# A change to a kernel

A Trainium2 kernel in raw Bass. Each change is traced through the code before it is run; then its result is given, and at the end why.

## The inputs

The reference program's inputs, by name, type and shape:

~~~text
L0_attn_x: float32 [2, 1024, 256]
L0_attn_q_kernel: float32 [256, 2048]
L0_attn_k_kernel: float32 [256, 512]
L0_attn_v_kernel: float32 [256, 512]
L0_attn_out_kernel: float32 [2048, 256]
L0_ffn_weight: float32 [256, 256]
L0_ffn_bias: float32 [256]
L1_attn_W_c: float32 [256, 64]
L1_attn_W_cp: float32 [256, 192]
L1_attn_W_qc: float32 [192, 2048]
L1_attn_W_qr: float32 [192, 1024]
L1_attn_W_kc: float32 [64, 2048]
L1_attn_W_kr: float32 [256, 64]
L1_attn_W_v: float32 [64, 2048]
L1_attn_W_o: float32 [2048, 256]
L1_attn_W_idx: float32 [256, 1024]
L1_attn_W_gate: float32 [256, 8]
L1_attn_W_sq: float32 [128, 128]
L1_attn_W_sk: float32 [128, 128]
L1_attn_W_sv: float32 [128, 128]
L1_attn_W_iout: float32 [128, 256]
L1_ffn_W_r: float32 [8, 256]
L1_ffn_b_r: float32 [8]
L1_ffn_W1: float32 [1024, 256]
L1_ffn_b1: float32 [1024]
L1_ffn_W2: float32 [256, 1024]
L1_ffn_b2: float32 [256]
L1_ffn_A1: float32 [8, 8, 256]
L1_ffn_B1: float32 [8, 1024, 8]
L1_ffn_A2: float32 [8, 8, 1024]
L1_ffn_B2: float32 [8, 256, 8]
L2_attn_wq: float32 [256, 256]
L2_attn_bq: float32 [256]
L2_attn_wk: float32 [256, 256]
L2_attn_bk: float32 [256]
L2_attn_wv: float32 [256, 256]
L2_attn_bv: float32 [256]
L2_attn_wo: float32 [256, 256]
L2_attn_bo: float32 [256]
L2_ffn_gate_w: float32 [256, 8]
L2_ffn_w1: float32 [8, 256, 128]
L2_ffn_b1: float32 [8, 128]
L2_ffn_w2: float32 [8, 128, 256]
L2_ffn_b2: float32 [8, 256]
L2_ffn_shared_w1: float32 [256, 256]
L2_ffn_shared_b1: float32 [256]
L2_ffn_shared_w2: float32 [256, 256]
L2_ffn_shared_b2: float32 [256]
L3_attn_Wqk: float32 [256, 256]
L3_attn_bqk: float32 [256]
L3_attn_Wv: float32 [256, 256]
L3_attn_bv: float32 [256]
L3_attn_Wu: float32 [256, 256]
L3_attn_bu: float32 [256]
L3_attn_Wo: float32 [256, 256]
L3_attn_bo: float32 [256]
L3_attn_ln_g: float32 [256]
L3_attn_ln_b: float32 [256]
L3_ffn_weight: float32 [256, 256]
L3_ffn_rram_variation: float32 [256, 256]
~~~

## The kernel

This version passes the check below. Parts that the changes do not touch are left out, as marked.

~~~python
from contextlib import ExitStack
import numpy as np
import concourse.bass as bass
from concourse import mybir
F32 = mybir.dt.float32
BF16 = mybir.dt.bfloat16
U32 = mybir.dt.uint32
ACT = mybir.ActivationFunctionType
ALU = mybir.AluOpType
AX = mybir.AxisListType
P = 128
NB, SEQ, D = 2, 1024, 256
# ... lines 13 to 16 left out
BLOCKS = NB * SEQ // BLK
# ... lines 18 to 26 left out
class Steps:
# ... lines 28 to 35 left out
    def then(self, ins):
        self.hold(self.mark(ins))
# ... lines 38 to 60 left out
        return self.named[name]
    def __getitem__(self, name):
        return self.named[name]
    def ps(self, name, shape, dt=F32):
        return self.stack.enter_context(self.nc.psum_tensor(f"{self.tag}_{name}", shape, dt))
    def sem(self, name):
        self.sems.append(self.nc.alloc_semaphore(f"{self.tag}_{name}"))
        return self.sems[-1]
    def block(self):
        return self.nc.Block()
def norm_phase(nc, G, tag, load=None, keep=None, ternary=None):
    with Phase(nc, tag) as ph:
        stats = ph.sb("stats", [P, 2, TPB, 6])
        mv = ph.sb("mv", [P, BLOCKS * TPB, 2])
        veps = ph.sb("veps", [P, BLOCKS * TPB])
        neg_mean = ph.sb("neg_mean", [P, BLOCKS * TPB])
        rstd = ph.sb("rstd", [P, BLOCKS * TPB])
        shift = ph.sb("shift", [P, BLOCKS * TPB])
        xn = None if keep is not None else ph.sb("xn", [P, 2, TPB, D])
        low = ph.sb("low", [P, TPB, D]) if ternary else None
        turned = [ph.ps(f"turned{j}", [P, KC, BLK]) for j in range(2)]
        agg_done = ph.sem("agg_done")
        var_ready = ph.sem("var_ready")
        rstd_ready = ph.sem("rstd_ready")
        xn_ready = ph.sem("xn_ready")
        last_ready = ph.sem("last_ready")
        tern_ready = ph.sem("tern_ready")
        turn_done = ph.sem("turn_done")
        out_act = ph.sem("out_act")
        out_dve = ph.sem("out_dve")
        dve_steps = ph.sem("dve_steps")
        x_flat = G.x[:].rearrange("p b i d -> p (b i) d")
        xnT_flat = G.xnT[:].rearrange("p k b t -> p k (b t)")
        keep_flat = keep[:].rearrange("p b i d -> p (b i) d") if keep is not None else None
        threshold, scale = ternary if ternary else (0.0, 1.0)
        from_dve = 1
        first, G.loading = G.loading, False
        def rows(n):
            return slice(n * TPB, (n + 1) * TPB)
        def normal(n, j):
            return keep_flat[:, n * TPB + j] if keep is not None else xn[:, n % 2, j]
        with ph.block() as block:
            if load:
                @block.sync
                def _(sp):
                    load(sp)
            @block.gpsimd
            def _(pool):
                for n in range(BLOCKS):
                    pool.wait_ge(var_ready, 2 * n + 2)
                    nc.gpsimd.tensor_tensor(rstd[:, rows(n)], veps[:, rows(n)], G.minus_half[:], ALU.pow)\
                        .then_inc(rstd_ready, 1)
                    pool.wait_ge(rstd_ready, 2 * n + 1)
                    nc.gpsimd.tensor_tensor(shift[:, rows(n)], neg_mean[:, rows(n)], rstd[:, rows(n)], ALU.mult)\
                        .then_inc(rstd_ready, 1)
            @block.vector
            def _(dve):
                steps = Steps(dve, dve_steps)
                def empty(n):
                    dve.wait_ge(turn_done, n + 1)
                    for k in range(from_dve, KC):
                        ins = nc.vector.tensor_scalar(xnT_flat[:, k, n * BLK:(n + 1) * BLK], turned[n % 2][:, k], scale, None, ALU.mult)
                    ins.then_inc(out_dve, 1)
                def normalise(n):
                    at = n * TPB + TPB - 1
                    dve.wait_ge(rstd_ready, 2 * n + 1)
                    if n >= 2:
                        dve.wait_ge(turn_done, n - 1)
                    nc.vector.tensor_scalar(normal(n, TPB - 1), x_flat[:, at], mv[:, at, 0:1], rstd[:, at:at + 1],
                                            ALU.subtract, ALU.mult).then_inc(last_ready, 1)
                for n in range(BLOCKS):
                    if first:
                        dve.wait_ge(G.x_in[n], 16)
                    for j in range(TPB):
                        s = steps.mark(nc.vector.bn_stats(stats[:, n % 2, j], x_flat[:, n * TPB + j]))
                    steps.hold(s)
                    for j in range(TPB):
                        nc.vector.bn_aggr(mv[:, n * TPB + j], stats[:, n % 2, j]).then_inc(agg_done, 1)
                    dve.wait_ge(agg_done, (n + 1) * TPB)
                    nc.vector.tensor_scalar(veps[:, rows(n)], mv[:, rows(n), 1], EPS, None, ALU.add).then_inc(var_ready, 1)
# ... lines 141 to 152 stand in the diff
            @block.tensor
            def _(pe):
                for n in range(BLOCKS):
                    pe.wait_ge(tern_ready if ternary else xn_ready, n + 1)
                    if not ternary:
                        pe.wait_ge(last_ready, n + 1)
                    if n >= 2:
                        pe.wait_ge(out_act, n - 1)
                        pe.wait_ge(out_dve, n - 1)
                    for k in range(KC):
                        for j in range(TPB):
                            ins = nc.tensor.transpose(turned[n % 2][:, k, j * P:(j + 1) * P],
                                                      normal(n, j)[:, k * P:(k + 1) * P], G.ident[:])
                    ins.then_inc(turn_done, 1)
            @block.scalar
            def _(act):
                def empty(n):
                    act.wait_ge(turn_done, n + 1)
                    for k in range(from_dve):
                        ins = nc.scalar.activation(xnT_flat[:, k, n * BLK:(n + 1) * BLK], turned[n % 2][:, k], ACT.Copy, scale=scale)
                    ins.then_inc(out_act, 1)
                for n in range(BLOCKS):
                    act.wait_ge(rstd_ready, 2 * n + 2)
                    if n >= 2:
                        act.wait_ge(turn_done, n - 1)
                    for j in range(TPB if ternary else TPB - 1):
                        at = slice(n * TPB + j, n * TPB + j + 1)
                        ins = nc.scalar.activation(normal(n, j), x_flat[:, n * TPB + j], ACT.Identity,
                                                   bias=shift[:, at], scale=rstd[:, at])
                    ins.then_inc(xn_ready, 1)
                    if n:
                        empty(n - 1)
                empty(BLOCKS - 1)
NH, NKV, HD = 16, 4, 128
GROUP = NH // NKV
CAP = 50.0
def load_l0_attn(nc, G, W, sem):
    def load(sp):
        I = G.dram
        for dst, src in ((W.q[:], I["L0_attn_q_kernel"].rearrange("(k p) n -> p k n", p=P)),
                         (W.k[:], I["L0_attn_k_kernel"].rearrange("(k p) n -> p k n", p=P)),
                         (W.v[:], I["L0_attn_v_kernel"].rearrange("(k p) n -> p k n", p=P)),
                         (W.o[:], I["L0_attn_out_kernel"].rearrange("(h p) n -> p h n", p=P)),
                         (W.cos[:], I["l0_cos"]), (W.sin[:], I["l0_sin"])):
            sp.dma_start(dst, src).then_inc(sem, 16)
    return load
def l0_attn(nc, G):
    with Phase(nc, "l0w") as W:
        W.q = W.sb("q", [P, KC, NH * HD])
        W.k = W.sb("k", [P, KC, NKV * HD])
        W.v = W.sb("v", [P, KC, NKV * HD])
        W.o = W.sb("o", [P, NH, D])
        W.cos = W.sb("cos", [P, SEQ])
        W.sin = W.sb("sin", [P, SEQ])
        w_in = W.sem("w_in")
        LOADS = 6 * 16
        norm_phase(nc, G, "l0n", load=load_l0_attn(nc, G, W, w_in))
        l0_attn_tiles(nc, G, W, w_in, LOADS)
def l0_attn_tiles(nc, G, W, w_in, LOADS):
    with Phase(nc, "l0a") as ph:
        xs = ph.sb("xs", [P, KC, NB, P])
        qT = ph.sb("qT", [P, NH, NB, P])
        kT = ph.sb("kT", [P, 2, NKV, NB, P])
        v = ph.sb("v", [P, 2, NB, NKV, HD + 1])
        rope_a = ph.sb("rope_a", [P, 2, BLK])
        rope_b = ph.sb("rope_b", [P, 2, BLK])
        capped = ph.sb("capped", [P, 2, BLK])
        probs = ph.sb("probs", [P, 2, 2, BLK])
        rden = ph.sb("rden", [P, GROUP])
        enc = ph.sb("enc", [P, 2, GROUP, HD])
        encT = ph.sb("encT", [P, NB, NH, P])
        proj = ph.ps("proj", [P, 2, BLK])
        score = ph.ps("score", [P, 2, BLK])
        pv = ph.ps("pv", [P, 2, BLK])
        turned = ph.ps("turned", [P, BLK])
        y = ph.ps("y", [P, NB, D])
        UNITS = NKV * NB
        KB, QB = NKV // 2, NH // 2
        ROPES = KB + QB
        SCALE = float(HD) ** -0.5 / CAP
# ... lines 233 to 262 left out
        with ph.block() as block:
            @block.gpsimd
            def _(pool):
# ... lines 266 to 273 left out
                def mask(t, u):
                    for c in range(2):
                        hold_apart(pool, exp_done, now(t, 2 * UNITS, 2 * u + c + 1), apart)
                        part = probs[:, u % 2, c].rearrange("p (h t) -> p h t", h=GROUP)
                        sign = 1 if c == 0 else -1
                        nc.gpsimd.affine_select(out=part, in_=part, compare_op=ALU.is_ge, fill=0.0,
# ... lines 280 to 433 left out
            def _(dve):
# ... lines 435 to 463 left out
                def body(t, par, nxt):
                    steps = Steps(dve, dve_steps, t, UNITS)
                    def normalise(u):
# ... lines 467 to 470 left out
                        steps.then(nc.vector.reciprocal(r, rows[:, :, :, HD:HD + 1]))
# ... lines 472 to 491 left out
def staged_linear(nc, G, tag, wT, bias, w_in=None, loads=0, store=False):
    PAIRS = 2
    with Phase(nc, tag) as ph:
# ... lines 495 to 501 left out
        with ph.block() as block:
# ... lines 503 to 540 left out
            def _(dve):
# ... lines 542 to 544 left out
                with dve.Fori(0, TILES // PAIRS) as it:
                    steps = Steps(dve, dve_steps, it, PAIRS if bias is not None else 0)
                    for j in range(PAIRS):
                        dve.wait_ge(y_done, now(it, PAIRS, j + 1, credit=True))
                        x_tile = G.x[:, :, bass.ds(it * PAIRS + j, 1), :].rearrange("p b i d -> p b (i d)")
                        if bias is not None:
                            steps.then(nc.vector.tensor_tensor(x_tile, x_tile, spread(bias[:].unsqueeze(1), [P, NB, D]), ALU.add))
                        nc.vector.tensor_tensor(x_tile, y[j][:], x_tile, ALU.add).then_inc(x_added, 1)
                    steps.close()
def l0_ffn(nc, G, load_ahead=None):
    with Phase(nc, "f0w") as W:
# ... lines 556 to 565 left out
        with Phase(nc, "f0b") as ph:
# ... lines 567 to 569 left out
            steps_sem, bw_ready, turn_done = ph.sem("steps"), ph.sem("bw_ready"), ph.sem("turn_done")
            with ph.block() as block:
                @block.vector
                def _(dve):
# ... lines 574 to 576 left out
                    steps.then(nc.vector.tensor_scalar(bw[:], w[:], 0.0, 2.0, ALU.is_ge, ALU.mult))
                    steps.then(nc.vector.tensor_scalar(alpha[:], alpha[:], 1.0 / D, None, ALU.mult))
# ... lines 579 to 581 left out
                    steps.then(nc.vector.tensor_tensor(bw[:], bw[:], w[:], ALU.subtract))
# ... lines 583 to 601 left out
        I = G.dram
# ... lines 603 to 616 left out
def l1_attn(nc, G, before=None):
    with Phase(nc, "l1w") as W:
# ... lines 619 to 633 left out
        with Phase(nc, "l1v") as V:
            for name, shape in (("qcT", [P, NH, QL]), ("kcT", [P, NH, KVL]), ("vT", [P, NH, KVL]), ("o", [P, NH, D]),
# ... lines 636 to 638 left out
                                ("xn", [P, NB, TILES, D]), ("gateT", [IH, NB, SEQ])):
# ... lines 640 to 645 left out
            norm_phase(nc, G, "l1n", load=load, keep=W.early["xn"])
# ... lines 647 to 692 left out
def l1_latents(nc, G, W):
    with Phase(nc, "l1l") as ph:
# ... lines 695 to 713 left out
        with ph.block() as block:
            @block.gpsimd
            def _(pool):
                with pool.Fori(0, BLOCKS) as it:
# ... lines 718 to 720 left out
            def _(pe):
                pe.sem_inc(all_done, 1)
                pe.wait_ge(W.w_in, W.loads)
                with pe.Fori(0, BLOCKS) as it:
# ... lines 725 to 743 left out
            def _(act):
                act.sem_inc(act_done, 1)
                act.sem_inc(key_read, 1)
                with act.Fori(0, BLOCKS) as it:
# ... lines 748 to 757 left out
            def _(dve):
                dve.sem_inc(dve_done, 1)
                dve.wait_ge(W.w_in, W.loads)
                with dve.Fori(0, BLOCKS) as it:
# ... lines 762 to 766 left out
                    steps.then(nc.vector.tensor_tensor(rope_b[:], swapped[:], W.sin[0:DR, pos], ALU.mult))
# ... lines 768 to 770 left out
def l1_sparse(nc, G, W):
    with Phase(nc, "l1s") as ph:
# ... lines 773 to 800 left out
        with ph.block() as block:
# ... lines 802 to 806 left out
            def _(dve):
                steps = Steps(dve, dve_sem)
                nc.vector.memset(ones[:], 1.0)
                for b in range(NB):
                    steps.then(nc.vector.max(top[:, b], W.early["gateT"][:, b]))
                    steps.then(nc.vector.max_index(index[:, b], top[:, b], W.early["gateT"][:, b]))
                steps.then(nc.vector.tensor_copy(index_f[:], index[:]))
# ... lines 814 to 832 left out
                steps.then(nc.vector.scalar_tensor_tensor(logits[:], work[:, 3], float(ID) ** -0.5, W.early["same"][:], ALU.mult, ALU.add))
                steps.then(nc.vector.tensor_reduce(top1[:], logits[:], AX.X, ALU.max, negate=True))
                marks["top1"] = steps.n
                dve.wait_ge(exp_done, 1)
                steps.then(nc.vector.reciprocal(total[:], total[:]))
# ... lines 838 to 849 left out
            def _(pe):
# ... lines 851 to 855 left out
                for b in range(NB):
                    for k in range(KC):
                        for i in range(TILES):
                            ins = nc.tensor.matmul(selx_p[:, k, b], W.early["xn"][:, b, i, k * P:(k + 1) * P], pick[:, b, i],
# ... lines 860 to 889 left out
def l1_queries(nc, G, W, Q, b):
    with Phase(nc, f"l1r{b}") as ph:
# ... lines 892 to 903 left out
        with ph.block() as block:
            @block.tensor
            def _(pe):
                with pe.Fori(0, BPB) as it:
                    for p in range(PAIRS):
                        def product(out, part):
                            nc.tensor.matmul(out[:], W.q0[:, p, part * P:(part + 1) * P],
                                             W.cp0[:, b, bass.ds(it * BLK, BLK)], start=True, stop=False)
                            return nc.tensor.matmul(out[:], W.q1[:, p, part * P:(part + 1) * P],
# ... lines 913 to 1180 left out
def route(nc, dve, steps, apart, logits, top, index, index_f, hot, iota8):
# ... lines 1182 to 1187 left out
    steps.then(nc.vector.tensor_copy(index_f[:], index[:, :, 0:2]))
# ... lines 1189 to 1212 left out
def l1_ffn_blocks(nc, G, W, w_in, LOADS):
    with Phase(nc, "f1b") as ph:
# ... lines 1215 to 1262 left out
        with ph.block() as block:
            @block.gpsimd
            def _(pool):
# ... lines 1266 to 1279 left out
                with pool.Fori(0, BLOCKS - 1) as it:
                    body(it, it + 1)
                body(BLOCKS - 1, None)
            @block.tensor
            def _(pe):
# ... lines 1285 to 1359 left out
                with pe.Fori(0, BLOCKS - 1) as it:
                    body(it, it + 1)
                body(BLOCKS - 1, None)
            @block.scalar
            def _(act):
# ... lines 1365 to 1395 left out
                with act.Fori(0, BLOCKS - 1) as it:
                    body(it, it + 1)
                body(BLOCKS - 1, None)
            @block.vector
            def _(dve):
# ... lines 1401 to 1403 left out
                def router(it):
# ... lines 1405 to 1409 left out
                    nc.vector.tensor_tensor(expo[:], top[:], spread(top[:, :, 0:1], [P, TPB, 8]), ALU.subtract).then_inc(top_ready, 1)
                    steps.then(nc.vector.tensor_scalar(hot[:], hot[:], SCALING, None, ALU.mult))
                    nc.vector.tensor_copy(slot[:, :, 0], hot[:, :, 0])
                    steps.then(nc.vector.tensor_tensor(slot[:, :, 1], hot[:, :, 1], hot[:, :, 0], ALU.subtract))
# ... lines 1414 to 1418 left out
                    steps.then(nc.vector.tensor_reduce(total[:], expo[:], AX.X, ALU.add))
                    steps.then(nc.vector.reciprocal(total[:], total[:]))
                    steps.then(nc.vector.tensor_tensor(w[:], expo[:, :, 0:2], spread(total[:].unsqueeze(2), [P, TPB, 2]), ALU.mult))
                    steps.then(nc.vector.tensor_reduce(w_sum[:], w[:], AX.X, ALU.add))
                    steps.then(nc.vector.tensor_tensor(hot_w[:], hot[:], spread(w[:].unsqueeze(3), [P, TPB, 2, E1]), ALU.mult))
# ... lines 1424 to 1449 left out
                with dve.Fori(0, BLOCKS - 1) as it:
                    body(it, it + 1)
                body(BLOCKS - 1, None)
# ... lines 1453 to 1483 left out
def linear_project(nc, G, W, tag, gated):
    with Phase(nc, tag) as ph:
# ... lines 1486 to 1488 left out
        low = ph.sb("low", [P, NB, 2 * D])
# ... lines 1490 to 1505 left out
        with ph.block() as block:
# ... lines 1507 to 1554 left out
            def _(act):
                act.sem_inc(turn_out, NB)
                def functions(i, b):
# ... lines 1558 to 1562 left out
                    nc.scalar.activation(expo[:, b, 0:QK], low[:, b, 0:QK], ACT.Exp).then_inc(expo_done, 1)
# ... lines 1564 to 1575 left out
            def _(dve):
# ... lines 1577 to 1579 left out
                with dve.Fori(0, TILES) as it:
                    steps = Steps(dve, dve_steps, it, 3 * NB)
                    for b in range(NB):
                        dve.wait_ge(prod_done, now(it, NB, b + 1, credit=True))
                        steps.then(nc.vector.tensor_tensor(s[:, b], prod[b][:, 0:3 * D], W["b"][:], ALU.add))
                        nc.vector.tensor_scalar(low[:, b, 0:QK], s[:, b, 0:QK], 0.0, None, ALU.min).then_inc(s_ready, 1)
                    for b in range(NB):
                        steps.then(nc.vector.tensor_scalar(relu[:, b, 0:QK], s[:, b, 0:QK], 0.0, -1.0 if gated else 0.0, ALU.max, ALU.add))
                        dve.wait_ge(expo_done, now(it, NB, b + 1))
                        dve.wait_ge(turn_done, before(it, NB, b + 1))
                        steps.then(nc.vector.tensor_tensor(q[:, b], expo[:, b, 0:D], relu[:, b, 0:D], ALU.add))
# ... lines 1591 to 1623 left out
def linear_output(nc, G, W, tag, gated):
    with Phase(nc, tag) as ph:
# ... lines 1626 to 1647 left out
        with ph.block() as block:
# ... lines 1649 to 1701 left out
            def _(dve):
# ... lines 1703 to 1709 left out
                def turn(i, first):
                    steps = Steps(dve, dve_steps, i, 3 * NB + 1 if gated else 2 * NB + 1)
                    add_bias = lambda: steps.mark(nc.vector.tensor_tensor(x_tile(i), x_tile(i), spread(W["bo"][:].unsqueeze(1), [P, NB, D]), ALU.add))
                    if gated:
# ... lines 1714 to 1722 left out
                        for b in range(NB):
# ... lines 1724 to 1726 left out
                            steps.then(nc.vector.scalar_tensor_tensor(o, prod[b][:, :, 0:P], mv[:, b, 0:1], ug, ALU.subtract, ALU.mult))
# ... lines 1728 to 1732 left out
                    else:
                        add_bias()
                        for b in range(NB):
                            dve.wait_ge(prod_done, now(i, NB, b + 1, credit=True))
                            steps.then(nc.vector.tensor_scalar(den[:, b], prod[b][:, :, P:P + HPC], 1e-8, None, ALU.add))
                            steps.then(nc.vector.reciprocal(den[:, b], den[:, b]))
# ... lines 1739 to 1772 left out
def l2_ffn_blocks(nc, G, W, w_in, LOADS):
    with Phase(nc, "f2b") as ph:
# ... lines 1775 to 1812 left out
        with ph.block() as block:
            @block.gpsimd
            def _(pool):
                with pool.Fori(0, BLOCKS) as it:
# ... lines 1817 to 1819 left out
            def _(pe):
# ... lines 1821 to 1862 left out
                with pe.Fori(0, BLOCKS - 1) as it:
                    body(it, it + 1)
                body(BLOCKS - 1, None)
            @block.scalar
            def _(act):
# ... lines 1868 to 1883 left out
                with act.Fori(0, BLOCKS - 1) as it:
                    body(it, it + 1)
                body(BLOCKS - 1, None)
            @block.vector
            def _(dve):
# ... lines 1889 to 1893 left out
                def choose(t):
# ... lines 1895 to 1900 left out
                    nc.vector.tensor_tensor(expo[:], top[:, :, 1], top[:, :, 0], ALU.subtract).then_inc(gap_ready, 1)
                def weigh(t):
                    steps = Steps(dve, gate_steps, t, GATE_STEPS)
                    dve.wait_ge(expo_done, now(t, 1, 1))
                    steps.then(nc.vector.tensor_scalar(g[:, :, 0], expo[:], 1.0, None, ALU.add))
                    steps.then(nc.vector.reciprocal(g[:, :, 0], g[:, :, 0]))
                    steps.then(nc.vector.tensor_tensor(g[:, :, 1], expo[:], g[:, :, 0], ALU.mult))
                    steps.then(nc.vector.tensor_tensor(hot_g[:], hot[:], spread(g[:].unsqueeze(3), [P, TPB, 2, E2]), ALU.mult))
# ... lines 1909 to 1949 left out
                with dve.Fori(0, BLOCKS - 1) as it:
                    body(it, it + 1)
                body(BLOCKS - 1, None)
def l3_ffn(nc, G):
    with Phase(nc, "f3w") as W:
        w = W.sb("w", [P, KC, D])
        variation = W.sb("variation", [P, KC, D])
        low = W.sb("low", [P, KC, D])
# ... lines 1958 to 1963 left out
        norm_phase(nc, G, "f3n", load=load, ternary=(TH_X, SC_X))
        with nc.Block() as block:
            @block.vector
            def _(dve):
                steps = Steps(dve, steps_sem)
                dve.wait_ge(w_in, 2 * 16)
                nc.vector.tensor_scalar(low[:], w[:], -TH_W, SC_W, ALU.is_lt, ALU.mult)
                steps.then(nc.vector.tensor_scalar(wT[:], w[:], TH_W, SC_W, ALU.is_gt, ALU.mult))
                steps.then(nc.vector.tensor_tensor(wT[:], wT[:], low[:], ALU.subtract))
# ... lines 1973 to 1976 left out
def program(nc, dram, out):
    RETIRED.clear()
    with Phase(nc, "g") as G:
# ... lines 1980 to 1984 left out
        G.x_in = [G.sem(f"x_in{n}") for n in range(BLOCKS)]
# ... lines 1986 to 1988 left out
        with nc.Block() as block:
            @block.sync
            def _(sp):
                for n in range(BLOCKS):
# ... lines 1993 to 2091 left out
~~~

## The check

Each version is built for the chip and then run in the instruction-level simulator with its race detector on. The run must end, and the outputs must be finite and agree with the reference within bounds. A version can fail by a data race, a semaphore race, a deadlock, NaN or inf, wrong values, a read of memory that it has not written, or a refusal by the build. The simulator fills memory that was never written with NaN and refuses most reads of bytes that still belong to an earlier tile.

## Change 1, to the kernel above

~~~diff
--- before.py
+++ after.py
@@ -141,12 +141,18 @@
                     nc.vector.tensor_scalar(neg_mean[:, rows(n)], mv[:, rows(n), 0], -1.0, None, ALU.mult).then_inc(var_ready, 1)
                     if n in (1, 2) and not ternary:
                         normalise(n - 1)
+                def quantise(n):
+                    part = xn[:, n % 2]
+                    dve.wait_ge(xn_ready, n + 1)
+                    if n:
+                        dve.wait_ge(tern_ready, n)
+                    steps.then(nc.vector.tensor_scalar(low[:], part, -threshold, None, ALU.is_lt))
+                    nc.vector.scalar_tensor_tensor(part, part, threshold, low[:], ALU.is_gt, ALU.subtract).then_inc(tern_ready, 1)
+                if ternary:
+                    quantise(0)
                 for n in range(BLOCKS):
-                    if ternary:
-                        part = xn[:, n % 2]
-                        dve.wait_ge(xn_ready, n + 1)
-                        steps.then(nc.vector.tensor_scalar(low[:], part, -threshold, None, ALU.is_lt))
-                        nc.vector.scalar_tensor_tensor(part, part, threshold, low[:], ALU.is_gt, ALU.subtract).then_inc(tern_ready, 1)
+                    if ternary and n + 1 < BLOCKS:
+                        quantise(n + 1)
                     empty(n)
                     if not ternary and n + 2 < BLOCKS:
                         normalise(n + 2)
~~~

### Trace

1. The diff has two parts.
 - It adds a function `quantise(n)` in the vector block of `norm_phase`. It touches `xn[:, n % 2]`, the single `low` tile, and semaphores `xn_ready`, `dve_steps` and `tern_ready`. Its new line is `if n: dve.wait_ge(tern_ready, n)`. The two arithmetic instructions are copied unchanged.
 - With `ternary` set, it calls `quantise(0)` before the last loop, then `quantise(n + 1)` ahead of `empty(n)` for `n + 1 < BLOCKS`. The old inline body is removed. Non-ternary phases keep `empty(n)` and `normalise(n + 2)`.

2. Sizes. `probs[:, u % 2, c].rearrange("p (h t) -> p h t", h=GROUP)` with `GROUP` = 4 and t presumably P = 128 gives `BLK` = 512. Hence `TPB` = 4 and `BLOCKS` = 2·1024/512 = 4, and with D = 256 `KC` = 2. Each `turned[j]` is 2·512·4 = 4096 bytes, two banks. No allocation changes.

3. Names. `steps`, `threshold`, `low`, `xn` and `tern_ready` are all bound in enclosing scopes before any call. `xn` is None when `keep` is given and `low` is None when `ternary` is absent. The only ternary call shown, `ternary=(TH_X, SC_X)` in `l3_ffn`, passes no `keep`, so both tiles exist. Non-ternary phases define the function but never call it.

4. Number of calls. `quantise(0)` runs once, then n = 0, 1, 2 call `quantise(1)`, `(2)`, `(3)`; n = 3 calls none. That gives four increments of `tern_ready`. PE waits for 1, 2, 3, 4, so its last wait is met.

5. Removed ordering. Formerly `empty(n)` stood between two quantisations, and its `dve.wait_ge(turn_done, n + 1)` implied that the tensor engine had seen `tern_ready`, so the second instruction had completed. Now `quantise(0)` and `quantise(1)` are adjacent. Can `quantise(1)` overwrite `low` while the `scalar_tensor_tensor` of block 0 still reads it? The Trainium skill warns that Vector engine issue order alone does not make same-engine dependencies safe.
 - `quantise(1)` waits `tern_ready` >= 1, raised at completion of block 0's `scalar_tensor_tensor`.
 - `quantise(2)` waits >= 2 and `quantise(3)` waits >= 3. Each value needs exactly the preceding quantisation's increment, since m calls precede `quantise(m)`.
 The write-after-read on `low` is therefore ordered at every trip.

6. Read-after-write inside one call. The first instruction goes through `steps.then`, which is `self.hold(self.mark(ins))`, so the second waits for `low` to land and for the first read of `part` to end. The `Steps` internals are left out, but the printed `then` marks and holds each instruction. The count continues from the `bn_stats` marks of the same object, all of them held in order by `steps.hold(s)`.

7. Source data. Does `quantise(m)` see complete activations? It waits `xn_ready` >= m + 1. ACT increments once per block on the last of its four activations (`range(TPB if ternary else TPB - 1)` gives 4), on a strict FIFO engine. The threshold matches the old one, `n + 1` for block n.

8. Deadlock, first trips. The statistics loop finishes without any `turn_done` wait, as `normalise` is not called with `ternary`; its waits are on loads and its own increments. GpSimd can produce all of `rstd_ready`.
 - ACT writes block 0 (`xn_ready` 1) and block 1 (`xn_ready` 2), then stops at `empty(0)`, waiting for `turn_done` 1.
 - DVE runs `quantise(0)`, giving `tern_ready` 1. At n = 0, `quantise(1)` needs `xn_ready` 2, which ACT produces before its `empty(0)`. No cycle.
 - PE transposes block 0 after `tern_ready` 1 and raises `turn_done` to 1. DVE `empty(0)` and ACT `empty(0)` both pass.

9. Middle trip, n = 1. DVE needs `xn_ready` 3 for `quantise(2)`. ACT iteration 2 requires `rstd_ready` 6 and `turn_done` 1, both available, and its earlier `empty(0)` needs only `turn_done` 1. So ACT advances without DVE `empty(1)`. `quantise(2)` then raises `tern_ready` to 3, and DVE `empty(1)` waits for `turn_done` 2. PE block 1 needs only `tern_ready` 2 and, as n < 2, no `out_*` wait.

10. n = 2. `quantise(3)` needs `xn_ready` 4. ACT iteration 3 follows its `empty(1)`, which needs `turn_done` 2, and waits `turn_done` >= 2 itself. PE block 1 is already enabled. Then `empty(2)` needs PE block 2: `tern_ready` 3, `out_act` 1, `out_dve` 1. DVE `empty(0)` and ACT `empty(0)` have supplied these. n = 3 runs `empty(3)`, needing PE block 3: `tern_ready` 4, `out_act` 2 and `out_dve` 2, from the two `empty(1)`. ACT reaches `empty(1)` at its iteration 2 and `empty(3)` last. All waits have a producer that is earlier in every chain.

11. Slot reuse in `xn`. While PE reads block n in slot n % 2, DVE now writes slot (n + 1) % 2. Does anyone still read block n − 1 there? ACT wrote block n + 1 only after `turn_done` >= n, raised by the last transpose of block n − 1, and DVE started after `xn_ready` n + 2. For example, `quantise(2)` on slot 0 follows ACT block 2, which follows PE block 0. The chain also covers `quantise(0)`'s write, since PE waited `tern_ready` 1. ACT's write of block 3 in slot 1 needs `turn_done` 2, hence `tern_ready` 2, hence the end of `quantise(1)`.

12. PSUM. DVE `empty(n)` now starts later and may run beside PE writing block n + 1. That is `turned[(n + 1) % 2]`, in separate banks. PE returns to `turned[n % 2]` at block n + 2 only after `out_dve` >= n + 1 and `out_act` >= n + 1, the two empties of block n. ACT reads k = 0 and DVE reads k = 1; with 512 fp32 each, these are different banks.

13. Semaphore race. `tern_ready` may now stand at n + 2 when PE waits for n + 1. All increments come from DVE, and each later one is issued only after a wait for the previous one, so value v always means quantisation v − 1 ended. `xn_ready` still has ACT as its only incrementer, and the phase-end totals are unchanged.

14. Values and operands. The formula (x > threshold) − (x < −threshold), the `empty` scale, operand types and memories are the same as before, and no engine receives a new kind of operand.

15. Weighing. No fault was found. The riskiest new access is the rewrite of `low` by `quantise(n + 1)` directly behind block n's reader; `dve.wait_ge(tern_ready, n)` closes it with the right count. The wait graph has no cycle over four blocks. The version is expected to pass.

Verdict before the run: it passes the check (chance of passing: 96 in 100).

### Result

The version passed the check.

## Why change 1 passed

A near version failed with a data race:

~~~text
RaceCondition: Single-core race (core 0)
WRITE(f3n_low) without proper synchronization with prior op READ(f3n_low) which is DVE instruction #2894, but this WRITE is only synchronized with DVE instructions through #2893.
Prior Instruction I-17576 : DVE TensorScalarPtr wait:S[f3n_dve_steps]>=17 out=[dt.float32@f3n_xn_set:[[2048, 128], [1, 1024]]] in=[dt.float32@f3n_xn_set:[[2048, 128], [1, 1024]], 0.33, dt.float32@f3n_low_set:[[1024, 128], [1, 1024]]] op0=AluOpType.is_gt reverse0=False op1=AluOpType.subtract reverse1=False apply_transpose=False is_tensor_scalar_addr=False is_scalar_tensor_tensor=True is_tensor_tensor_scan=False negate_second_output=False  update:S[f3n_tern_ready]++1
[cut]
~~~

From that version to this one:

~~~diff
--- before.py
+++ after.py
@@ -145,4 +145,6 @@
                     part = xn[:, n % 2]
                     dve.wait_ge(xn_ready, n + 1)
+                    if n:
+                        dve.wait_ge(tern_ready, n)
                     steps.then(nc.vector.tensor_scalar(low[:], part, -threshold, None, ALU.is_lt))
                     nc.vector.scalar_tensor_tensor(part, part, threshold, low[:], ALU.is_gt, ALU.subtract).then_inc(tern_ready, 1)
~~~

The change puts `quantise(1)` directly behind `quantise(0)`; before `quantise(2)` and `quantise(3)` only `empty(0)` and `empty(1)` stand, whose `turn_done` waits do not cover the quantisation just before. All calls use the single tile `low`. The easiest break is the next `tensor_scalar(low[:], ...)` overwriting `low` while the previous `scalar_tensor_tensor` still reads it. `steps.then` covers only the first instruction of each call; the reader increments `tern_ready` instead.

In the passing kernel, `empty(n)` stood between two quantisations. Its `dve.wait_ge(turn_done, n + 1)` could be met only after PE had waited for `tern_ready` n + 1, so the reader had finished. Here `if n: dve.wait_ge(tern_ready, n)` replaces that chain. The waits for 1, 2 and 3 each match the increment of the call just before.

The near version lacks only those two lines. Its message names the read of `f3n_low` by I-17576, DVE instruction #2894, which waits for `f3n_dve_steps` >= 17 and updates `f3n_tern_ready`. Four blocks of four `bn_stats` give 16 steps, and the first `low` write is step 17, so this is block 0's reader. The later write was synchronized only through #2893; it is likely the `low` write of `quantise(1)`, as the message is cut before naming it.

The deciding rule comes from the message: issue order on DVE does not count as order between a read and a later write; a wait or an explicit drain must cover the read.

On a chip. No chip run of this version is shown, and a pass in the simulator leaves that open.

The trace in hindsight. The forecast was right. One phrase in step 15 is too wide: `quantise(n + 1)` stands directly behind block n's reader only for n = 0, since `empty(n - 1)` lies between them later; the wait is needed there too, so the conclusion holds. Step 5 decided it: it names the removed `turn_done` chain and the reuse of `low`, and closes the pair with the `tern_ready` wait. Step 2 rested on a guess, "t presumably P = 128"; the message's 1024 elements per partition for `low`, 2048 for `xn` and the step value 17 agree with `TPB` 4 and `BLOCKS` 4. Step 6 relied on the left-out internals of `Steps`; the printed wait for 17 fits its reading. The pass settles for the simulator the doubts on deadlock (steps 8 to 10), `xn` slots (step 11) and PSUM banks (step 12).

To carry over. When software pipelining brings two uses of a single-buffered tile next to each other on the Vector queue, find which wait in the moved-away code had covered the last reader. Check that a new wait on that reader's own semaphore carries the right count on every trip.
